# A change to a kernel

A Trainium2 kernel in raw Bass. Each change is traced through the code before it is run; then its result is given, and at the end why.

## The inputs

The reference program's inputs, by name, type and shape:

~~~text
L0_attn_x: float32 [8, 1024, 256]
L0_attn_Wq: float32 [256, 256]
L0_attn_bq: float32 [256]
L0_attn_Wk: float32 [256, 256]
L0_attn_bk: float32 [256]
L0_attn_Wv: float32 [256, 256]
L0_attn_bv: float32 [256]
L0_attn_Wp: float32 [256, 256]
L0_attn_bp: float32 [256]
L0_attn_rel_bias_table: float32 [32, 16]
L0_ffn_col_emb: float32 [16, 256]
L0_ffn_gate_w1: float32 [256, 128]
L0_ffn_gate_b1: float32 [128]
L0_ffn_gate_w2: float32 [128, 16]
L0_ffn_gate_b2: float32 [16]
L0_ffn_W_cols: float32 [16, 256, 64]
L0_ffn_b_cols: float32 [16, 64]
L0_ffn_proj_w: float32 [1024, 256]
L0_ffn_proj_b: float32 [256]
L0_ffn_ln_g: float32 [256]
L0_ffn_ln_b: float32 [256]
~~~

## The kernel

This version passes the check below. Parts that the changes do not touch are left out, as marked.

~~~python
from contextlib import ExitStack
import numpy as np
import concourse.bass as bass
from concourse import mybir
from concourse.alu_op_type import AluOpType as ALU
F32 = mybir.dt.float32
BF16 = mybir.dt.bfloat16
ACT = mybir.ActivationFunctionType
AX = mybir.AxisListType
P = 128
B, T, C = 8, 1024, 256
H, D = 16, 16
GH = 4
NG = H // GH
NT = T // P
CT = 2
CH = CT * P
NC = T // CH
KC = C // P
E = 16
N = 64
EM = E * N // P
BUCKETS = 32
LOWEST = -3.0e38
OFF = -1.0e30
STACK = 6 * D
Q_PARTS = (0, 0, 0, 1, 1, 2)
K_PARTS = (0, 1, 2, 0, 1, 0)
LEAD = NG + 1
HALF = 512
EXTRA = E
QKV = 3 * C + EXTRA
STEPS = [
# ... lines 34 to 37 left out
NS = len(STEPS)
SLOTS = NS * GH
BIASED = [0, 1, 2, 6, 7, 8, 9]
LAST_STEP = (2, NS - 1)
RING = 3
PROBS = 4
SETUP = 2
ROW_TILES = [
# ... lines 46 to 53 left out
EARLY, LATE = range(3), range(3, len(ROW_TILES))
ALL_ROWS = [(h, k) for ks in (EARLY, LATE) for h in range(GH) for k in ks]
ROW_AT = {row: at for at, row in enumerate(ALL_ROWS)}
FIRST_LATE = (0, LATE[0])
PV_AFTER = 8
SPREAD = 4
SHEAR = 3 * P
N_OFF = 512
CHOSEN_STEPS = 8
NORM_STEPS = 5
M_PIECE = 2
C_PIECES = CT * EM // M_PIECE
N_PIECES = 2
BESIDE = {1: [('columns', 3)],
          2: [('widen', None), ('columns', 4)],
          3: [('center', None)],
          4: [('columns', 5)],
          5: [('columns', 6)],
          6: [('columns', 7)],
          7: [('x_turn', None)],
          9: [('y2_stats', None)],
          8: [('ffn_in', None)],
          10: [('skip', None)],
          11: [('qk_begun', 0), ('qk', 0)],
          12: [('load_q', None), ('v', 0)],
          15: [('finish', None), ('qk_begun', 1)],
          16: [('qk', 1)],
          17: [('hidden', None)],
          19: [('keep_rest', None), ('v', 1)],
          21: [('gate', None), ('o_turn', 0)],
          23: [('qk_turn', 0), ('choose', None)],
          25: [('left', 0), ('tie', None), ('middle', 0)],
          24: [('rest_in', None)],
          26: [('choice', None), ('y_turn', 0)],
          28: [('load_k', None), ('project_begun', 0)],
          29: [('project', 0)],
          30: [('qk_turn', 1)],
          31: [('left', 1), ('mask_turn', None)],
          32: [('y_turn', 1)],
          34: [('middle', 1)],
          35: [('project_begun', 1)],
          37: [('project', 1)]}
OPENING = [("stats", None), ("columns", 0), ("columns", 1), ("columns", 2)]
NEURONS = [("neurons", (k, m)) for k in range(EM // N_PIECES) for m in range(N_PIECES)]
FIRST = ["stats", "center", "x_turn", "qk_begun 0", "qk 0", "qk_begun 1", "qk 1", "v 0", "v 1", "hidden", "gate"]
BETWEEN = ["next center", "choose", "next x_turn", "qk_turn 0", "left 0", "middle 0", "later stats", "tie",
           "next qk_begun 0", "next qk 0", "qk_turn 1", "left 1", "choice", "middle 1", "next qk_begun 1", "next qk 1",
           "mask_turn", "next v 0", "next v 1", "next hidden", "next gate"]
FINAL = [stage for stage in BETWEEN if stage.split()[0] not in ("next", "later")]
CLOSING = [("load", None), ("load_v", None), ("neurons", (0, 0)), ("neurons", (0, 1)), ("pv", NS - 1), ("o_out", 1),
           ("neurons", (1, 0)), ("neurons", (1, 1)), ("neurons", (2, 0)), ("shift", None),
           ("neurons", (2, 1)), ("neurons", (3, 0)), ("neurons", (3, 1)), ("o_turn", 1), ("shift_turn", None)]
FRONT = {"stats", "center", "x_turn", "qk_begun", "qk", "v", "hidden", "gate", "choose", "tie", "choice",
         "qk_turn", "mask_turn", "left", "middle"}
FFN = {"ffn_in", "skip", "rest_in", "neurons"}
FFN_LATER = {"columns", "y2_stats", "finish", "keep_rest"}
BANKED = {"x_turn", "qk", "v", "gate", "qk_turn", "mask_turn", "o_turn", "shift_turn",
          "columns", "y_turn", "project"}
PE_TIME = {"score": 2, "pv": 9, "columns": 9, "neurons": 10, "x_turn": 4, "qk": 9, "v": 9, "qk_begun": 9,
           "project_begun": 9, "hidden": 9, "qk_turn": 4, "mask_turn": 2, "o_turn": 4, "y_turn": 4,
           "project": 9}
DVE_TIME = {"score": 2, "center": 7, "qk": 6, "v": 5, "gate": 1, "choose": 3, "tie": 4, "choice": 3,
            "y2_stats": 10, "mask_turn": 3, "left": 6, "o_turn": 6, "project": 6, "finish": 7, "stats": 10}
def with_rows(plan, first, last, rows):
    spare, most = [], 0
    for at, (stage, arg) in enumerate(plan):
        if first <= at < last:
            dve = 8 if (stage, arg) == ("columns", C_PIECES - 1) else DVE_TIME.get(stage, 0)
            most += PE_TIME.get(stage, 0) - dve + (SPREAD if stage == "score" else 0)
        spare.append(most)
    whole, placed, out = max(spare[first:last]), 0, []
    for at, p in enumerate(plan):
        if at == first:
            out += [("row", row) for row in rows[:2]]
            placed = 2
        if at == last:
            out += [("row", row) for row in rows[placed:]]
            placed = len(rows)
        out.append(p)
        while first <= at < last and placed < len(rows) * spare[at] // whole:
            out.append(("row", rows[placed]))
            placed += 1
    return out
NEEDS = {"qk_begun": "x_turn", "qk": "x_turn", "v": "x_turn", "hidden": "x_turn",
         "project_begun": "y_turn", "project": "y_turn",
         "y_turn": "o_turn", "y2_stats": "columns", "choose": "v"}
class Order:
    def __init__(self):
        self.stages, self.banks, self.rings, self.used = [], 0, 0, {}
    def add(self, stage, g, arg=None):
        needs = self.used.get(NEEDS.get(stage))
        if stage in ("left", "middle"):
            needs = self.used["qk_turn", arg]
        if stage == "gate":
            needs = self.used["hidden"]
        if stage == "pv":
            needs = self.used["score", arg]
        self.stages.append((stage, g, arg, self.banks, self.rings, needs))
        ringed = stage in ("score", "neurons", "hidden")
        self.used[stage] = self.rings if ringed else self.banks
        self.used[stage, arg[0] if stage == "score" else arg] = self.used[stage]
        self.banks += stage in BANKED and not (stage == "columns" and arg < C_PIECES - 1)
        self.rings += ringed and not (stage == "neurons" and arg[1] < N_PIECES - 1)
def iteration(batch):
    o = Order()
    for g in range(NG):
        has_front = batch + (g + LEAD) // NC < B
        has_ffn = batch + (g + 2) // NC < B
        has_later = batch + (g + 1) // NC < B
        has_next = not (batch == B - 1 and g == NG - 1)
        has_load = batch < B - 1 or g + 2 < NG
        plan = list(OPENING)
        for i in range(SLOTS):
            s, h = divmod(i, GH)
            plan.append(("score", (s, h)))
            if i >= PV_AFTER and (i - PV_AFTER) % GH == 0:
                done = (i - PV_AFTER) // GH
                plan.append(("pv", done))
                if done == LAST_STEP[0]:
                    plan.append(("o_out", 0))
            plan += [(stage, arg + 2 * (g == 0) if stage in ("y_turn", "project_begun", "project") else arg)
                     for stage, arg in BESIDE.get(i, [])]
        plan += [("pv", s) for s in range((SLOTS - 1 - PV_AFTER) // GH + 1, NS - 1)]
        plan += CLOSING
        def here(stage):
            return (has_front if stage in FRONT else has_ffn if stage in FFN else has_later if stage in FFN_LATER
                    else has_next if stage in ("widen", "shift", "shift_turn")
                    else has_load if stage in ("load_q", "load_k", "load", "load_v")
                    else (g == NG - 1 or (g == 0 and batch > 0)) if stage in ("y_turn", "project_begun", "project")
                    else True)
        plan = [(stage, arg) for stage, arg in plan if here(stage)]
        if has_next:
            plan = with_rows(plan, 0, plan.index(("shift", None)), ALL_ROWS)
        for stage, arg in plan:
            o.add(stage, g, arg)
    if batch == B - 1:
        for k in range(NC // 2, NC):
            o.add("y_turn", NG - 1, k)
            o.add("project_begun", NG - 1, k)
            o.add("project", NG - 1, k)
    return o
def prologue():
    o = Order()
    def add(stage, g):
        stage, *arg = stage.removeprefix("next ").removeprefix("later ").split()
        o.add(stage, g, int(arg[0]) if arg else None)
    def between(g, beside):
        for stage in BETWEEN:
            at = g + {"next": 1, "later": 2}.get(stage.split()[0], 0)
            if at < 0:
                add(stage, at)
            for stage, at, arg in beside.get(stage, []):
                o.add(stage, at, arg)
    for stage in FIRST:
        add(stage, -LEAD)
        if stage == "x_turn":
            o.add("stats", -4)
    between(-5, {})
    between(-4, {"middle 1": [("load_q", -2, None), ("load_k", -2, None)],
                 "next hidden": [("skip", -2, None)]})
    pieces = [[(stage, -2, arg) for stage, arg in NEURONS[k:k + N_PIECES]] for k in range(0, len(NEURONS), N_PIECES)]
    between(-3, {**dict(zip(("next x_turn", "next qk 0", "next qk 1", "next v 1"), pieces)),
                 "middle 1": [("load_q", -1, None), ("load_k", -1, None)], "next gate": [("rest_in", -2, None)]})
    early = len(EARLY) * GH
    rows = [[("row", -1, row) for row in ALL_ROWS[k:k + 2]] for k in range(0, early, 2)]
    between(-2, {**dict(zip(("choose", "left 0", "middle 0", "next qk 1", "next v 1", "next gate"), rows)),
                 "middle 1": [("load", -2, None), ("load_v", -2, None)]})
    plan = [(stage, int(arg[0]) if arg else None) for stage, *arg in map(str.split, FINAL)]
    plan += [("y2_stats", None), ("ffn_in", None), ("load", None), ("widen", None), ("finish", None)]
    plan += [("skip", None), ("load_v", None), ("keep_rest", None), ("rest_in", None)] + NEURONS
    for stage, arg in [("columns", k) for k in range(C_PIECES)]:
        o.add(stage, -1, arg)
    done = early
    for at, (stage, arg) in enumerate(plan):
        o.add(stage, -1, arg)
        upto = early + (len(ALL_ROWS) - early) * (at + 1) // len(plan)
        for row in ALL_ROWS[done:upto]:
            o.add("row", -1, row)
        done = upto
    o.add("shift", -1)
    o.add("shift_turn", -1)
    return o
def layer_kernel(nc, a, out):
    ctx = ExitStack()
    with ctx:
        def sb(name, shape, dt=F32):
            return ctx.enter_context(nc.sbuf_tensor(name, shape, dt))
        def pb(name, shape, dt=F32):
            return ctx.enter_context(nc.psum_tensor(name, shape, dt))
        def sem(name):
            return ctx.enter_context(nc.semaphore(name))
        kept_d = nc.dram_tensor("kept_d", (B, NC, P, 2, CT * C), F32, kind="Internal").ap()
        parts_d = nc.dram_tensor("parts_d", (B, 3, 2 * KC, P, T), BF16, kind="Internal").ap()
        v_d = nc.dram_tensor("v_d", (B, P, NT, C), F32, kind="Internal").ap()
        rest_d = nc.dram_tensor("rest_d", (B, P, NT, C), F32, kind="Internal").ap()
        offsets_d = nc.dram_tensor("offsets_d", (2, H, N_OFF), F32, kind="Internal").ap()
        sheared_d = nc.dram_tensor("sheared_d", (2, H, P, SHEAR), F32, kind="Internal").ap()
# ... lines 251 to 272 left out
        stats = sb("stats", [P, CT, 6])
# ... lines 274 to 280 left out
        skip = again[:, 0, :].rearrange("p (t f) -> p t f", f=C)
        ffn_t = again[:, 1, :].rearrange("p (k n) -> p k n", n=CH)
        def normed(g):
            return (skip, ffn_t) if g == -LEAD else (xn, xn_t)
        rest = sb("rest", [P, CT, C])
        qk = sb("qk", [P, CT, 2 * C])
        rot = sb("rot", [P, CT, 2 * C])
        parts = [sb(f"part{i}", [P, 2 * KC, CH], BF16) for i in range(3)]
        left = sb("left", [P, 2 * KC, P])
# ... lines 290 to 316 left out
        shift = sb("shift", [P, GH * NT])
# ... lines 318 to 342 left out
        bank_drained = [sem(f"bank_drained{i}") for i in range(2)]
# ... lines 344 to 388 left out
        inv_ready = sem("inv_ready")
        rest_in_done = [sem(f"rest_in{i}") for i in range(2)]
        result_out = [sem(f"result_out{i}") for i in range(2)]
        parts_of_run = [prologue(), iteration(0), iteration(1), iteration(B - 2), iteration(B - 1)]
        LOOPS = B - 3
        assert parts_of_run[2].banks % 2 == 0 and parts_of_run[2].rings % RING == 0
        def run(engine, body):
            banks, rings = 0, 0
            for order, b in zip(parts_of_run, (-1, 0, None, B - 2, B - 1)):
                if b is None:
# ... lines 399 to 402 left out
                    banks += LOOPS * order.banks
                    rings += LOOPS * order.rings
                else:
                    body(order.stages, b, (banks // 2 + SETUP, banks % 2), (rings, rings % RING))
                    banks += order.banks
                    rings += order.rings
        def bank_use(bank_n, use):
            return (use + bank_n[1]) % 2, bank_n[0] + (use + bank_n[1]) // 2
        def projected(b, g):
            return b if g == NG - 1 else b - 1
        def chunk_of(b, g):
            n = g + LEAD
            if g < 0:
                return n // NC, n % NC, n
            fb, c = b + n // NC, n % NC
            return fb, c, fb * NC + c
        def ffn_of(b, g, ahead):
            m = g + ahead
            if g < 0:
                return m // NC, m % NC, m
            fb, c = b + m // NC, m % NC
            return fb, c, fb * NC + c
        def next_group(b, g):
            ab, ag = (0, 0) if g < 0 else (b, g + 1) if g + 1 < NG else (b + 1, 0)
            return ab, ag, ab * NG + ag
        def loaded_group(b, g):
            tb, tg = (0, g + 2) if g < 0 else (b, g + 2) if g + 2 < NG else (b + 1, g + 2 - NG)
            return tb, tg, tb * NG + tg
        def wait(eng, s, value):
            if not isinstance(value, int) or value > 0:
                eng.wait_ge(s, value)
        def alone(eng):
            eng.sem_inc(counted, 1)
        block = ctx.enter_context(nc.Block())
        @block.sync
        def _(sp):
            def every(ap1d, n):
                return bass.AP(ap1d.tensor, 0, [[0, P], [1, n]])
            x_v = a["x"].rearrange("b (c t p) f -> b c p t f", c=NC, p=P)
            out_v = out.rearrange("b (c t p) f -> b c p t f", c=NC, p=P)
            def load_x(fb, c):
                wait(sp, xn_ready, fb * NC + c - 1)
                alone(sp)
                sp.dma_start(x[:, c % 2], x_v[fb, c]).then_inc(x_in[c % 2], 16)
# ... lines 447 to 486 left out
            def load_near():
                sp.wait_ge(sheared, 32)
                for r, near in enumerate((near_cols, near_rows)):
                    sp.dma_start(near[:, :, :], bass.AP(sheared_d.tensor, r * H * P * SHEAR + P - r,
                                                        [[SHEAR - 1, P], [P * SHEAR, H], [1, 2 * P]])) \
                        .then_inc(near_in, 16)
            def load_half(tb, tg, part, of, at, stack, landed):
                lanes = slice((tg % 2) * GH * D, (tg % 2 + 1) * GH * D)
                times = slice(part * HALF, (part + 1) * HALF)
                for r in range(2 * 3):
                    src = parts_d[tb, of[r], at + tg // 2, lanes, times].rearrange("(d h) t -> d h t", d=D)
                    sp.dma_start(stack[tg % 2][r * D:(r + 1) * D, :, times], src).then_inc(landed[tg % 2], 16)
            def body(stages, b, bank_n, ring_n):
                for stage, g, arg, banks, rings, needs in stages:
# ... lines 501 to 538 left out
                    elif stage == "v" and arg == 1:
                        sp.wait_ge(v_ready, n * CT + CT)
                        alone(sp)
                        sp.dma_start(v_d[fb, :, c * CT:(c + 1) * CT, :], v[:, :, :]).then_inc(v_out, 16)
                    elif stage == "x_turn":
                        if g > -LEAD:
                            sp.wait_ge(bank_drained[i], use + 2)
                            alone(sp)
                            sp.dma_start(kept_d[fb, c], kept[:, :, :]).then_inc(kept_out, 16)
                        if not isinstance(n, int) or n + 2 < B * NC:
                            load_x(*((fb, c + 2) if c + 2 < NC else (fb + 1, c + 2 - NC)))
                    elif stage == "middle" and arg == 1:
                        for i, ready in enumerate((hi_ready, mid_ready, lo_ready)):
                            sp.wait_ge(ready, n * CT + CT)
                            alone(sp)
                            sp.dma_start(parts_d[fb, i, :, :, c * CH:(c + 1) * CH].rearrange("q p t -> p q t"),
                                         parts[i][:, :, :]).then_inc(parts_out[i], 16)
                        if g == 1 - LEAD:
                            load_near()
                    elif stage == "ffn_in":
                        mb, mc, m = ffn_of(b, g, 2)
                        sp.wait_ge(kept_out, m * 16)
                        alone(sp)
                        wait(sp, moments2_ready, m)
                        alone(sp)
                        sp.dma_start(again[:, :, :], kept_d[mb, mc]).then_inc(kept_in, 16)
                    elif stage == "rest_in":
                        mb, mc, m = ffn_of(b, g, 2)
                        wait(sp, rest_out, m * 16)
                        alone(sp)
                        sp.dma_start(rest[:, :, :], x_v[mb, mc]).then_inc(x_again, 16)
                    elif stage == "keep_rest":
                        mb, mc, m = ffn_of(b, g, 1)
                        sp.wait_ge(rest_all, m + 1)
                        alone(sp)
                        sp.dma_start(rest_d[mb, :, mc * CT:(mc + 1) * CT, :], rest[:, :, :]).then_inc(rest_out, 16)
                    elif stage == "shift_turn":
                        sp.wait_ge(bank_drained[i], use + 2)
                        for r in range(3):
                            sp.dma_start(stack_q[ag % 2][STACK + r:STACK + r + 1].rearrange("r h (q t) -> r (h q) t", t=P),
                                         shift_t[r * GH * NT:(r + 1) * GH * NT, :]).then_inc(shift_in, 16)
                    elif stage == "y_turn" and arg == 0:
                        sp.wait_ge(rest_out, (b + 1) * (NC * 16))
                        for k in range(2):
                            sp.wait_ge(result_out[k], b * (NC // 2 * 16) + 16)
# ... lines 584 to 586 left out
                    elif stage == "project":
                        pb = projected(b, g)
                        sp.wait_ge(bank_drained[i], use + 2)
                        alone(sp)
                        sp.dma_start(out_v[pb, arg], result[:, arg % 2]).then_inc(result_out[arg % 2], 16)
# ... lines 592 to 606 left out
        def _(pool):
# ... lines 608 to 621 left out
            pool.wait_ge(weights_in, LOADS * 16)
            pool.tensor_tensor(b_rest[:, :], b_rest[:, :], skip[:, 0, :], ALU.add).then_inc(rest_bias, 1)
            pool.wait_ge(rest_bias, 1)
            pool.wait_ge(embedded, 4)
            def body(stages, b, bank_n, ring_n):
                for stage, g, arg, banks, rings, needs in stages:
# ... lines 628 to 667 left out
                    elif stage == "skip":
                        mb, mc, m = ffn_of(b, g, 2)
                        wait(pool, kept_in, m * 16)
                        for t in range(CT):
                            ins = pool.tensor_tensor(skip[:, t, :], skip[:, t, :], b_proj[:, :], ALU.add)
                        ins.then_inc(skip_ready, 1)
                    elif stage == "qk":
                        t = arg
                        q4 = qk[:, t, :].rearrange("p (h s e) -> p h s e", s=2, e=D // 2)
                        q5 = qk[:, t, :].rearrange("p (g h s e) -> p g h s e", h=GH, s=2, e=D // 2)
                        r5 = rot[:, t, :].rearrange("p (g s e h) -> p g h s e", h=GH, s=2, e=D // 2)
                        def turned(k):
                            return rotary[:, c * CT + t, k, :].rearrange("p (g h e) -> p g h e", g=1, h=1) \
                                .to_broadcast((P, 2 * NG, GH, D // 2))
                        pool.wait_ge(bank_drained[i], use + 2)
                        wait(pool, hi_ready, n * CT + (t + 1 - CT))
                        pool.tensor_tensor(r5[:, :, :, 0, :], q5[:, :, :, 1, :], turned(2), ALU.mult)
                        pool.tensor_tensor(r5[:, :, :, 1, :], q5[:, :, :, 0, :], turned(1), ALU.mult) \
                            .then_inc(rope_step, 1)
                        pool.wait_ge(rope_step, n * (2 * CT) + (2 * t + 1))
                        pool.tensor_tensor(q4, q4, rotary[:, c * CT + t, 0, :].rearrange("p (h s e) -> p h s e", h=1, s=1)
                                           .to_broadcast((P, 2 * H, 2, D // 2)), ALU.mult).then_inc(rope_step, 1)
                        pool.wait_ge(rope_step, n * (2 * CT) + (2 * t + 2))
                        r4 = rot[:, t, :].rearrange("p (g d h) -> p g h d", h=GH, d=D)
                        pool.tensor_tensor(r4, qk[:, t, :].rearrange("p (g h d) -> p g h d", h=GH, d=D), r4, ALU.add) \
                            .then_inc(rot_ready, 1)
                    elif stage == "rest_in":
                        mb, mc, m = ffn_of(b, g, 2)
                        pool.wait_ge(x_again, (m + 1) * 16)
                        for t in range(CT):
                            ins = pool.tensor_tensor(rest[:, t, :], rest[:, t, :], b_rest[:, :], ALU.add)
                        ins.then_inc(rest_ready, 1)
                    elif stage == "middle":
                        t = arg
                        pool.wait_ge(mid_ready, n * CT + (t + 1))
                        wait(pool, parts_out[2], n * 16)
                        pool.tensor_tensor(parts[2][:, :, t * P:(t + 1) * P], left[:, :, :],
                                           parts[1][:, :, t * P:(t + 1) * P], ALU.subtract).then_inc(lo_ready, 1)
                    elif stage == "widen":
                        pool.wait_ge(v_in_done, gi * 16 + 16)
                        wait(pool, probs_used, (gi - 1) * NS + PROBS)
                        alone(pool)
                        pool.tensor_copy(v_aug[ag % 2][:, :, :, 0:D],
                                         v_in[:, :, :].rearrange("p t (h d) -> p t h d", d=D)) \
                            .then_inc(v_aug_ready, 1)
                    elif stage == "y2_stats":
                        mb, mc, m = ffn_of(b, g, 1)
                        wait(pool, rstd2_ready, m)
                        pool.wait_ge(moments2_ready, m + 1)
# ... lines 717 to 724 left out
        def _(act):
# ... lines 726 to 744 left out
            act.wait_ge(offsets_out, 16)
            def body(stages, b, bank_n, ring_n):
                for stage, g, arg, banks, rings, needs in stages:
                    fb, c, n = chunk_of(b, g)
# ... lines 749 to 770 left out
                    elif stage == "x_turn":
                        act.wait_ge(bank_filled[i], use + 1)
                        wait(act, kept_out, (n - 1) * 16)
                        for t in range(CT):
                            ins = act.activation(normed(g)[1][:, :, t * P:(t + 1) * P],
                                                 bank[:, t * C:(t + 1) * C].rearrange("p (k n) -> p k n", n=P),
                                                 ACT.Copy)
                        ins.then_inc(bank_drained[i], 1)
                    elif stage == "hidden":
                        act.wait_ge(ring_filled, tile_n + 1)
                        act.activation(hid_t[:, :], ring[(rings + ring_n[1]) % RING][:, 0:CH], ACT.Gelu,
                                       bias=b_hid[:, 0:1]).then_inc(ring_drained, 1)
                    elif stage == "gate":
                        act.wait_ge(bank_drained[i], use + 2)
                        act.activation(gate_th[:, :, :], gate_in[:, :, :], ACT.Tanh, scale=0.5) \
                            .then_inc(tanh_ready, 1)
# ... lines 787 to 796 left out
                    elif stage == "middle":
                        t = arg
                        j, turned = bank_use(bank_n, needs)
                        act.wait_ge(bank_drained[j], turned + 2)
                        wait(act, parts_out[1], n * 16)
                        act.activation(parts[1][:, :, t * P:(t + 1) * P], left[:, :, :], ACT.Copy) \
                            .then_inc(mid_ready, 1)
                    elif stage == "mask_turn":
                        act.wait_ge(bank_filled[i], use + 1)
                        act.activation(others_t[:, c, :], bank[0:E, 0:CH], ACT.Copy).then_inc(bank_drained[i], 1)
                    elif stage == "shift_turn":
                        act.wait_ge(bank_filled[i], use + 1)
                        wait(act, shift_in, gi * 48)
                        act.activation(shift_t[:, :], bank[:, :].bitcast(BF16)[0:3 * GH * NT, 0:P], ACT.Copy) \
                            .then_inc(bank_drained[i], 1)
                    elif stage == "neurons" and arg[1] == N_PIECES - 1:
                        if g == -2 and arg[0] == 0:
# ... lines 814 to 820 left out
                    elif stage == "y_turn":
                        act.wait_ge(bank_filled[i], use + 1)
                        for t in range(CT):
                            ins = act.activation(y_t[:, :, t * P:(t + 1) * P],
                                                 bank[:, t * C:(t + 1) * C].rearrange("p (k n) -> p k n", n=P),
                                                 ACT.Copy)
                        ins.then_inc(bank_drained[i], 1)
            run(act, body)
        @block.tensor
        def _(pe):
            pe.wait_ge(weights_in, LOADS * 16)
            pe.wait_ge(filled, FILLS)
            for r in range(2):
                pe.wait_ge(bank_drained[r], 1)
                pe.matmul(bank_pair[r][0:H, :], y2[0:BUCKETS + 1, 0, 0:H], qk[0:BUCKETS + 1, r, :],
                          start=True, stop=True).then_inc(bank_filled[r], 1)
            pe.wait_ge(bank_drained[0], 2)
            pe.wait_ge(embedded, 4)
            for k in range(KC):
# ... lines 840 to 843 left out
            pe.nop().then_inc(bank_filled[1], 1)
            pe.sem_inc(probs_used, PROBS)
            def body(stages, b, bank_n, ring_n):
                for stage, g, arg, banks, rings, needs in stages:
                    fb, c, n = chunk_of(b, g)
                    i, use = bank_use(bank_n, banks)
                    bank = bank_pair[i]
                    tile_n = ring_n[0] + rings
                    ab, ag, gi = next_group(b, g)
                    G = b * NG + g
                    if stage in BANKED | {"qk_begun", "project_begun"} and not (stage == "columns" and arg > 0):
                        pe.wait_ge(bank_drained[i], use + 1)
                    if NEEDS.get(stage) and stage not in ("y2_stats", "choose"):
                        j, needed = bank_use(bank_n, needs)
                        pe.wait_ge(bank_drained[j], needed + 2)
                    if stage == "score":
                        s, h = arg
                        pe.wait_ge(ring_drained, tile_n + 1)
                        if s == 0 and h == 0:
                            pe.wait_ge(shift_in, G * 48 + 48)
                        half, blocks, _ = STEPS[s]
                        for kb, q0, c0 in blocks:
                            w = (half + 1) * HALF - q0
                            ins = pe.matmul(ring[(rings + ring_n[1]) % RING][:, c0:c0 + w],
                                            stack_k[g % 2][:, h, kb * P:(kb + 1) * P],
                                            stack_q[g % 2][:, h, q0:q0 + w], start=True, stop=True)
                        ins.then_inc(ring_filled, 1)
                    elif stage == "pv":
# ... lines 872 to 875 left out
                        if s in (0, LAST_STEP[0] + 1):
                            pe.wait_ge(o_out, b * (2 * NG) + (2 * g + half + 1))
                        pe.wait_ge(ring_drained, ring_n[0] + (needs + (1 + RING)))
                        for kb, q0, c0 in blocks:
                            w = (half + 1) * HALF - q0
# ... lines 881 to 921 left out
                    elif stage == "gate":
                        pe.wait_ge(ring_drained, ring_n[0] + (needs + (1 + RING)))
                        for t in range(CT):
                            ins = pe.matmul(bank[:, t * E:(t + 1) * E], hid_t[:, t * P:(t + 1) * P],
# ... lines 926 to 990 left out
        def _(dve):
# ... lines 992 to 1002 left out
            def each(col):
                return col.rearrange("p (t o) -> p t o", o=1).to_broadcast((P, CT, E))
            def body(stages, b, bank_n, ring_n):
                for stage, g, arg, banks, rings, needs in stages:
# ... lines 1007 to 1050 left out
                    elif stage == "shift":
# ... lines 1052 to 1055 left out
                        step(1)
                        dve.tensor_copy(shift_p[:, 0, :], shift[:, :]).then_inc(shift_step, 1)
                        step(2)
                        dve.tensor_tensor(shift_l[:, 0, :], shift[:, :], shift_p[:, 0, :], ALU.subtract) \
# ... lines 1060 to 1067 left out
                    elif stage == "o_turn":
# ... lines 1069 to 1074 left out
                        dve.tensor_tensor(dst.rearrange("p i (h d) -> p i h d", d=D), o4[:, :, :, 0:D],
                                          inv[:, :, :].rearrange("p i (h o) -> p i h o", o=1)
                                          .to_broadcast((P, 4, GH, D)), ALU.mult).then_inc(bank_drained[i], 1)
                    elif stage == "stats":
                        dve.wait_ge(x_in[c % 2], (fb * (NC // 2) + (c // 2 + 1)) * 16)
# ... lines 1080 to 1089 left out
                    elif stage == "center":
# ... lines 1091 to 1095 left out
                        ins.then_inc(xn_ready, 1)
                    elif stage == "qk":
                        dve.wait_ge(bank_filled[i], use + 1)
                        wait(dve, rot_ready, n * CT + (arg + 1 - CT))
                        dve.tensor_tensor(qk[:, arg, :], bank[:, :], b_qkv[:, 0:2 * C], ALU.add) \
                            .then_inc(bank_drained[i], 1)
                    elif stage == "v":
                        dve.wait_ge(bank_filled[i], use + 1)
                        wait(dve, v_out, n * 16)
                        dve.tensor_tensor(v[:, arg, :], bank[:, 0:C], b_qkv[:, 2 * C:3 * C], ALU.add) \
                            .then_inc(v_ready, 1)
                        dve.wait_ge(norm_step, n * NORM_STEPS + 5)
                        dve.tensor_scalar(like[:, arg, :], bank[:, C:C + E], norm[:, 4, arg:arg + 1], 0.5,
                                          ALU.mult, ALU.add).then_inc(bank_drained[i], 1)
                    elif stage == "gate":
                        dve.wait_ge(bank_filled[i], use + 1)
                        dve.tensor_tensor(gate_in[:, :, :], bank[:, 0:CT * E].rearrange("p (t e) -> p t e", e=E),
                                          b_gate[:, :].rearrange("p (o e) -> p o e", o=1)
                                          .to_broadcast((P, CT, E)), ALU.add).then_inc(bank_drained[i], 1)
                    elif stage == "choose":
                        step = lambda k: dve.wait_ge(chosen, n * CHOSEN_STEPS + k)
                        dve.wait_ge(tanh_ready, n + 1)
                        j, liked = bank_use(bank_n, needs)
                        dve.wait_ge(bank_drained[j], liked + 2)
                        dve.scalar_tensor_tensor(out=logits[:, :, :], in0=gate_th[:, :, :], scalar=0.5,
                                                 in1=like[:, :, :], op0=ALU.mult, op1=ALU.add).then_inc(chosen, 1)
                        step(1)
                        dve.tensor_reduce(top[:, :], logits[:, :, :], AX.X, ALU.max).then_inc(chosen, 1)
                    elif stage == "tie":
                        step = lambda k: dve.wait_ge(chosen, n * CHOSEN_STEPS + k)
                        step(2)
                        dve.tensor_tensor(tied[:, :, :], logits[:, :, :], each(top[:, :]), ALU.is_equal) \
                            .then_inc(chosen, 1)
                        dve.tensor_tensor(below[:, :, :], logits[:, :, :], each(top[:, :]), ALU.subtract) \
                            .then_inc(chosen, 1)
                        step(3)
                        dve.tensor_tensor(ranked[:, :, :], tied[:, :, :],
                                          rank[:, :].rearrange("p (o e) -> p o e", o=1).to_broadcast((P, CT, E)),
                                          ALU.mult).then_inc(chosen, 1)
                    elif stage == "choice":
                        step = lambda k: dve.wait_ge(chosen, n * CHOSEN_STEPS + k)
                        step(5)
                        dve.tensor_reduce(first[:, :], ranked[:, :, :], AX.X, ALU.max).then_inc(chosen, 1)
                        step(6)
                        dve.tensor_tensor(others[:, :, :], ranked[:, :, :], each(first[:, :]), ALU.not_equal) \
                            .then_inc(chosen, 1)
                    elif stage == "mask_turn":
                        dve.wait_ge(share_ready, n + 1)
                        dve.tensor_reduce(total[:, :], shares[:, :, :], AX.X, ALU.add).then_inc(chosen, 1)
                        dve.wait_ge(chosen, n * CHOSEN_STEPS + 8)
                        dve.reciprocal(weight[:, c, :], total[:, :]).then_inc(weight_ready, 1)
                    elif stage == "left":
# ... lines 1148 to 1151 left out
                        dve.tensor_tensor(left[:, :, :], bank[:, :].rearrange("p (q n) -> p q n", n=P),
                                          parts[0][:, :, arg * P:(arg + 1) * P], ALU.subtract) \
                            .then_inc(bank_drained[i], 1)
                    elif stage == "columns" and arg == C_PIECES - 1:
                        dve.wait_ge(bank_filled[i], use + 1)
# ... lines 1157 to 1159 left out
                        for t in range(CT):
                            ins = dve.scalar_tensor_tensor(out=y2[:, t, :], in0=bank[:, t * C:(t + 1) * C],
                                                           scalar=weight[:, mc, t:t + 1], in1=skip[:, t, :],
                                                           op0=ALU.mult, op1=ALU.add)
                        ins.then_inc(bank_drained[i], 1)
                    elif stage == "y2_stats":
                        i, use = bank_use(bank_n, needs)
                        dve.wait_ge(bank_drained[i], use + 2)
                        for t in range(CT):
                            ins = dve.bn_stats(stats2[:, t, :], y2[:, t, :])
                        ins.then_inc(stats2_done, 1)
                        dve.wait_ge(stats2_done, ffn_of(b, g, 1)[2] + 1)
                        alone(dve)
                        for t in range(CT):
# ... lines 1174 to 1183 left out
                    elif stage == "project":
# ... lines 1185 to 1187 left out
                        dve.tensor_tensor(sum_, bank[:, :], sum_, ALU.add) \
                            .then_inc(bank_drained[i], 1)
            run(dve, body)
LOADS = 21
LATE_LOADS = KC + 3
FILLS = 9
_INS = {
# ... lines 1195 to 1226 left out
def kernel(**inputs):
# ... lines 1228 to 1232 left out
    for name, arr in list(given.items()) + list(shape_constants().items()):
        arrays[f"in_{name}_dram"] = arr
        args[name] = nc.dram_tensor(f"in_{name}_dram", arr.shape, mybir.dt.from_np(arr.dtype),
                                    kind="ExternalInput").ap()
    out = nc.dram_tensor("out_0_dram", (B, T, C), F32, kind="ExternalOutput").ap()
# ... lines 1238 to 1241 left out
~~~

## The check

Each version is built for the chip and then run in the instruction-level simulator with its race detector on. The run must end, and the outputs must be finite and agree with the reference within bounds. A version can fail by a data race, a semaphore race, a deadlock, NaN or inf, wrong values, a read of memory that it has not written, or a refusal by the build. The simulator fills memory that was never written with NaN and refuses most reads of bytes that still belong to an earlier tile.

## Change 1, to the kernel above

~~~diff
--- before.py
+++ after.py
@@ -66,34 +66,33 @@
 N_PIECES = 2
 BESIDE = {1: [('columns', 3)],
           2: [('widen', None), ('columns', 4)],
-          3: [('center', None)],
-          4: [('columns', 5)],
+          3: [('keep_rest', None)],
+          4: [('columns', 5), ('choice', None)],
           5: [('columns', 6)],
           6: [('columns', 7)],
           7: [('x_turn', None)],
           9: [('y2_stats', None)],
-          8: [('ffn_in', None)],
-          10: [('skip', None)],
+          8: [('mask_turn', None), ('ffn_in', None)],
+          10: [('skip', None), ('rest_in', None)],
           11: [('qk_begun', 0), ('qk', 0)],
           12: [('load_q', None), ('v', 0)],
-          15: [('finish', None), ('qk_begun', 1)],
+          15: [('qk_begun', 1)],
           16: [('qk', 1)],
           17: [('hidden', None)],
-          19: [('keep_rest', None), ('v', 1)],
+          19: [('v', 1)],
           21: [('gate', None), ('o_turn', 0)],
-          23: [('qk_turn', 0), ('choose', None)],
-          25: [('left', 0), ('tie', None), ('middle', 0)],
-          24: [('rest_in', None)],
-          26: [('choice', None), ('y_turn', 0)],
+          23: [('qk_turn', 0)],
+          25: [('left', 0), ('middle', 0)],
+          26: [('y_turn', 0)],
           28: [('load_k', None), ('project_begun', 0)],
           29: [('project', 0)],
           30: [('qk_turn', 1)],
-          31: [('left', 1), ('mask_turn', None)],
+          31: [('left', 1)],
           32: [('y_turn', 1)],
           34: [('middle', 1)],
           35: [('project_begun', 1)],
           37: [('project', 1)]}
-OPENING = [("stats", None), ("columns", 0), ("columns", 1), ("columns", 2)]
+OPENING = [("columns", 0), ("columns", 1), ("columns", 2)]
 NEURONS = [("neurons", (k, m)) for k in range(EM // N_PIECES) for m in range(N_PIECES)]
 FIRST = ["stats", "center", "x_turn", "qk_begun 0", "qk 0", "qk_begun 1", "qk 1", "v 0", "v 1", "hidden", "gate"]
 BETWEEN = ["next center", "choose", "next x_turn", "qk_turn 0", "left 0", "middle 0", "later stats", "tie",
@@ -102,11 +101,13 @@
 FINAL = [stage for stage in BETWEEN if stage.split()[0] not in ("next", "later")]
 CLOSING = [("load", None), ("load_v", None), ("neurons", (0, 0)), ("neurons", (0, 1)), ("pv", NS - 1), ("o_out", 1),
            ("neurons", (1, 0)), ("neurons", (1, 1)), ("neurons", (2, 0)), ("shift", None),
-           ("neurons", (2, 1)), ("neurons", (3, 0)), ("neurons", (3, 1)), ("o_turn", 1), ("shift_turn", None)]
-FRONT = {"stats", "center", "x_turn", "qk_begun", "qk", "v", "hidden", "gate", "choose", "tie", "choice",
-         "qk_turn", "mask_turn", "left", "middle"}
-FFN = {"ffn_in", "skip", "rest_in", "neurons"}
-FFN_LATER = {"columns", "y2_stats", "finish", "keep_rest"}
+           ("stats", None), ("choose", None), ("neurons", (2, 1)), ("neurons", (3, 0)), ("finish", None),
+           ("neurons", (3, 1)), ("tie", None), ("o_turn", 1), ("shift_turn", None), ("center", None)]
+FRONT = {"x_turn", "qk_begun", "qk", "v", "hidden", "gate", "choose", "tie", "qk_turn", "left", "middle"}
+FRONT_AHEAD = {"stats", "center"}
+FRONT_BEHIND = {"choice", "mask_turn"}
+FFN = {"ffn_in", "skip", "neurons"}
+FFN_LATER = {"columns", "y2_stats", "finish", "rest_in"}
 BANKED = {"x_turn", "qk", "v", "gate", "qk_turn", "mask_turn", "o_turn", "shift_turn",
           "columns", "y_turn", "project"}
 PE_TIME = {"score": 2, "pv": 9, "columns": 9, "neurons": 10, "x_turn": 4, "qk": 9, "v": 9, "qk_begun": 9,
@@ -136,7 +137,7 @@
     return out
 NEEDS = {"qk_begun": "x_turn", "qk": "x_turn", "v": "x_turn", "hidden": "x_turn",
          "project_begun": "y_turn", "project": "y_turn",
-         "y_turn": "o_turn", "y2_stats": "columns", "choose": "v"}
+         "y_turn": "o_turn", "y2_stats": "columns"}
 class Order:
     def __init__(self):
         self.stages, self.banks, self.rings, self.used = [], 0, 0, {}
@@ -176,7 +177,9 @@
         plan += [("pv", s) for s in range((SLOTS - 1 - PV_AFTER) // GH + 1, NS - 1)]
         plan += CLOSING
         def here(stage):
-            return (has_front if stage in FRONT else has_ffn if stage in FFN else has_later if stage in FFN_LATER
+            return (has_front if stage in FRONT
+                    else batch + (g + LEAD + 1) // NC < B if stage in FRONT_AHEAD
+                    else batch + (g + LEAD - 1) // NC < B if stage in FRONT_BEHIND else has_ffn if stage in FFN else has_later if stage in FFN_LATER
                     else has_next if stage in ("widen", "shift", "shift_turn")
                     else has_load if stage in ("load_q", "load_k", "load", "load_v")
                     else (g == NG - 1 or (g == 0 and batch > 0)) if stage in ("y_turn", "project_begun", "project")
@@ -185,7 +188,7 @@
         if has_next:
             plan = with_rows(plan, 0, plan.index(("shift", None)), ALL_ROWS)
         for stage, arg in plan:
-            o.add(stage, g, arg)
+            o.add(stage, g + (stage in FRONT_AHEAD) - (stage in FRONT_BEHIND), arg)
     if batch == B - 1:
         for k in range(NC // 2, NC):
             o.add("y_turn", NG - 1, k)
@@ -213,19 +216,19 @@
                  "next hidden": [("skip", -2, None)]})
     pieces = [[(stage, -2, arg) for stage, arg in NEURONS[k:k + N_PIECES]] for k in range(0, len(NEURONS), N_PIECES)]
     between(-3, {**dict(zip(("next x_turn", "next qk 0", "next qk 1", "next v 1"), pieces)),
-                 "middle 1": [("load_q", -1, None), ("load_k", -1, None)], "next gate": [("rest_in", -2, None)]})
+                 "middle 1": [("load_q", -1, None), ("load_k", -1, None)], "next gate": [("rest_in", -1, None)]})
     early = len(EARLY) * GH
     rows = [[("row", -1, row) for row in ALL_ROWS[k:k + 2]] for k in range(0, early, 2)]
     between(-2, {**dict(zip(("choose", "left 0", "middle 0", "next qk 1", "next v 1", "next gate"), rows)),
                  "middle 1": [("load", -2, None), ("load_v", -2, None)]})
-    plan = [(stage, int(arg[0]) if arg else None) for stage, *arg in map(str.split, FINAL)]
+    plan = [(stage, int(arg[0]) if arg else None) for stage, *arg in map(str.split, FINAL) if stage not in FRONT_BEHIND]
     plan += [("y2_stats", None), ("ffn_in", None), ("load", None), ("widen", None), ("finish", None)]
-    plan += [("skip", None), ("load_v", None), ("keep_rest", None), ("rest_in", None)] + NEURONS
+    plan += [("skip", None), ("load_v", None), ("stats", None)] + NEURONS + [("center", None)]
     for stage, arg in [("columns", k) for k in range(C_PIECES)]:
         o.add(stage, -1, arg)
     done = early
     for at, (stage, arg) in enumerate(plan):
-        o.add(stage, -1, arg)
+        o.add(stage, 0 if stage in FRONT_AHEAD else -1, arg)
         upto = early + (len(ALL_ROWS) - early) * (at + 1) // len(plan)
         for row in ALL_ROWS[done:upto]:
             o.add("row", -1, row)
@@ -412,13 +415,13 @@
             return b if g == NG - 1 else b - 1
         def chunk_of(b, g):
             n = g + LEAD
-            if g < 0:
+            if isinstance(b, int) and b < 0:
                 return n // NC, n % NC, n
             fb, c = b + n // NC, n % NC
             return fb, c, fb * NC + c
         def ffn_of(b, g, ahead):
             m = g + ahead
-            if g < 0:
+            if isinstance(b, int) and b < 0:
                 return m // NC, m % NC, m
             fb, c = b + m // NC, m % NC
             return fb, c, fb * NC + c
@@ -563,12 +566,12 @@
                         alone(sp)
                         sp.dma_start(again[:, :, :], kept_d[mb, mc]).then_inc(kept_in, 16)
                     elif stage == "rest_in":
-                        mb, mc, m = ffn_of(b, g, 2)
+                        mb, mc, m = ffn_of(b, g, 1)
                         wait(sp, rest_out, m * 16)
                         alone(sp)
                         sp.dma_start(rest[:, :, :], x_v[mb, mc]).then_inc(x_again, 16)
                     elif stage == "keep_rest":
-                        mb, mc, m = ffn_of(b, g, 1)
+                        mb, mc, m = ffn_of(b, g, 0)
                         sp.wait_ge(rest_all, m + 1)
                         alone(sp)
                         sp.dma_start(rest_d[mb, :, mc * CT:(mc + 1) * CT, :], rest[:, :, :]).then_inc(rest_out, 16)
@@ -692,7 +695,7 @@
                         pool.tensor_tensor(r4, qk[:, t, :].rearrange("p (g h d) -> p g h d", h=GH, d=D), r4, ALU.add) \
                             .then_inc(rot_ready, 1)
                     elif stage == "rest_in":
-                        mb, mc, m = ffn_of(b, g, 2)
+                        mb, mc, m = ffn_of(b, g, 1)
                         pool.wait_ge(x_again, (m + 1) * 16)
                         for t in range(CT):
                             ins = pool.tensor_tensor(rest[:, t, :], rest[:, t, :], b_rest[:, :], ALU.add)
@@ -853,7 +856,7 @@
                     G = b * NG + g
                     if stage in BANKED | {"qk_begun", "project_begun"} and not (stage == "columns" and arg > 0):
                         pe.wait_ge(bank_drained[i], use + 1)
-                    if NEEDS.get(stage) and stage not in ("y2_stats", "choose"):
+                    if NEEDS.get(stage) and stage != "y2_stats":
                         j, needed = bank_use(bank_n, needs)
                         pe.wait_ge(bank_drained[j], needed + 2)
                     if stage == "score":
@@ -1115,8 +1118,6 @@
                     elif stage == "choose":
                         step = lambda k: dve.wait_ge(chosen, n * CHOSEN_STEPS + k)
                         dve.wait_ge(tanh_ready, n + 1)
-                        j, liked = bank_use(bank_n, needs)
-                        dve.wait_ge(bank_drained[j], liked + 2)
                         dve.scalar_tensor_tensor(out=logits[:, :, :], in0=gate_th[:, :, :], scalar=0.5,
                                                  in1=like[:, :, :], op0=ALU.mult, op1=ALU.add).then_inc(chosen, 1)
                         step(1)
~~~

### Trace

1. The hunks in order.
- `BESIDE`/`OPENING`: `keep_rest` to slot 3, `choice` to 4, `mask_turn` to 8, `rest_in` to 10. `stats`, `center`, `choose`, `tie` and `finish` leave the slots.
- `CLOSING`: receives `stats`, `choose`, `finish`, `tie`, `center`.
- Stage sets: `FRONT_AHEAD` (g+1) and `FRONT_BEHIND` (g-1) are new. `rest_in` joins `FFN_LATER`, and `keep_rest` is in no set.
- `NEEDS` loses `choose`, and `here` and `o.add` shift g.
- Prologue: `rest_in` at -1, no `choice`/`mask_turn` for -1, no `keep_rest`, new `stats`/`center` at g=0.
- `chunk_of`/`ffn_of` test b instead of g.
- SP and Pool `rest_in` use ahead 1, `keep_rest` ahead 0 (`rest`, `x_again`, `rest_out`, `rest_all`).
- PE's exclusion of `choose` goes. DVE `choose` loses its wait on `bank_drained`.

2. Chunk numbers. In the prologue b = -1, so `center` at g=0 gives n = 5, (fb, c) = (1, 1). In iteration 0, `choice` at g=-1 gives n = 4, fb = 0+1, c = 0. For g=4 of batch b, n = 9 locally, so fb = b+2, c = 1, the same chunk as g=0 of batch b+1. A symbolic b fails `isinstance(b, int)` and takes the second branch, which is right. `next_group(b, -1)` would answer (0, 0), but the printed `choice` and `mask_turn` code uses only c and n.

3. Does every chunk get each stage once? Ahead: the prologue covers chunks 0..5, then iteration 0, g=0 does 6. The last is batch 6, g=1: 6 + 7//4 = 7, chunk 31. At g=2, 6 + 8//4 = 8 stops it. Behind: the prologue covers 0..3, iteration 0 g=0 does 4, and batch 6 g=3 does 6 + 7//4 = 7, chunk 31. Batch 7 g=0 gives 8 and stops. No chunk is missing or doubled.

4. Is the shared bank of `columns` broken? `self.banks` advances only at piece 7, now still slot 6. Between pieces 0 and 7 stand `widen`, `keep_rest` and `choice`, none in `BANKED`. `mask_turn` at slot 8 comes after. For the ring, between `neurons (2, 0)` and `(2, 1)` come `shift`, `stats`, `choose`, and between `(3, 0)` and `(3, 1)` comes `finish`. None is ringed. A steady iteration holds the same banked and ringed stages as before, so parity and the modulo 3 stand.

5. The `rest` buffer. Prologue: `rest_in` at -1, m = 0, waits for nothing; `finish` at -1 is m = 0. Iteration 0, g=0: `keep_rest` m = 0 waits `rest_all` 1 and brings `rest_out` to 16. `rest_in` m = 1 waits `rest_out` 16, then loads; Pool waits `x_again` 32 and adds. `finish` m = 1 is in the closing. The load can therefore not overtake the store. A middle group, b=3 g=2, has keep m = 14 reaching 240 and load m = 15 waiting 240. At the end, batch 7 g=2 has finish m = 31, and g=3 has keep m = 31 reaching 512, with `rest_in` excluded. The body of `finish` is left out, but its m is unchanged.

6. Does `y_turn` 0 still find all of `rest_d`? SP waits `(b + 1) * (NC * 16)` at slot 26 of g=3. At slot 3 of that group `keep_rest` has m = 4b+3, so the count reaches exactly (4b+4)*16. The store is issued earlier on SP, and it waits only on the previous group's `finish`. There is no cycle. Every next increment follows `rest_in`'s wait for the full previous count, so separate stores do not blend in this semaphore.

7. SP stalls. At slot 8 `ffn_in` waits `moments2_ready` m for g+2, supplied by `y2_stats` of slot 9, which depends on `columns` and not on the waiting SP DMA. `rest_in` at slot 10 waits only for the earlier store. Pool waits for `x_again` before `qk`; that load needs no later Pool work. No cycle is seen.

8. `x`. `stats` n+1 in the closing needs the load issued at `x_turn` n-1, one group earlier. For n = 5, the DVE wait is (1*2+0+1)*16 = 48, met by chunks 1, 3, 5; chunk 5 was requested at `x_turn` n = 3. `load_x` for n+2 at `x_turn` n waits `xn_ready` n+1, now already given by the previous closing.

9. `xn` and norm. `center` n+1 overwrites `xn` after the closing, while PE transposes chunk n at slot 7 and SP stores `kept`. Its own guards are left out; they take n from the chunk, and chunk order is kept: in the prologue, `x_turn` -1 issues the store before `center` 0. DVE reads `norm[:, 4, ...]` in `v` at slots 12 and 19, ahead of `stats` n+1, so new norm values follow from a DVE instruction queued behind those reads.

10. The removed wait: who orders `like` before `choose`? Its write ends in `.then_inc(bank_drained[i], 1)` of `v`, no longer waited. `choose` waits `tanh_ready` n+1. ACT's tanh waits `bank_drained` use+2 of `gate`, raised by the DVE `gate_in` addition, which is queued after both `like` writes. The Trainium skill's PSUM page makes VectorE's queue strict FIFO, and its Vector page warns that a same-engine read after write needs a semaphore or an intervening operation. Here both stand: the `gate_in` addition intervenes, its completion passes through ACT, and the code elsewhere puts one increment on the last of a pair of writes. The `like` write precedes that instruction in the pipeline, so the read is ordered.

11. The `chosen` chain. `choose` gives 1, 2; `tie` 3, 4, 5; `choice` waits 5 and 6 and gives 6, 7; `mask_turn` gives 8. The order choose, tie, (next group) choice, mask, choose keeps each count at n*8+k. The prologue ends with chunk 4 at 37, and slot 4 of group 0 waits 4*8+5 = 37, then 38. Next `choose` (n = 5) starts from 40.

12. Overwrites of `others`, `others_t`, `weight`. `choice` n+1 writes `others` after PE's transpose of n; DVE has meanwhile waited for `bank_filled` of later PE work such as `qk`. For chunks 30 and 31, chunk 31's front stages in batch 6 g=2 stand between. `mask_turn` in group g writes slot g%4, held by chunk g; `columns` for m = g ran in group g-1, and `neurons` for that chunk earlier. The new entry, chunk g+4, is first read by `neurons` in group g+2. So both directions close.

13. `y2` for `finish`. It is rewritten by `columns` 7 at slot 6 of the next group, after `finish` in DVE order, and `y2_stats` of the next chunk comes later still. `with_rows` still ends before `shift`; `whole` stays positive since the first `columns` gives 9, and all rows are placed by `last`.

14. Weighing. No fault found. The riskiest access is the read of `like` in `choose` without its own wait, closed by `dve.wait_ge(tanh_ready, n + 1)` through the gate drain. The remaining doubt lies in the left-out bodies of `center`, `finish` and `stats`. The forecast is a pass.

Verdict before the run: it passes the check (chance of passing: 82 in 100).

### Result

The version passed the check. It also gave the right result on a Trainium2 chip.

## Why change 1 passed

A near version deadlocked:

~~~text
DeadlockException: Deadlock detected!
simulate(): machine quiescent with 48 timeline(s) still parked — deadlock:
  core 0 I-13531: parked on SemWait { wait: SyncWait { sync_type: semaphore, id: 116, ant_name: Some("ring_filled"), wait_mode: sem_ge_imm, wait_value: Some(39), wait_reg: None }, receive_overhead_ns: 7 }
  core 0 I-2141: parked on SemWait { wait: SyncWait { sync_type: semaphore, id: 129, ant_name: Some("kept_in"), wait_mode: sem_ge_imm, wait_value: Some(32), wait_reg: None }, receive_overhead_ns: 35 }
[cut]
~~~

From that version to this one:

~~~diff
--- before.py
+++ after.py
@@ -72,4 +72,5 @@
           6: [('columns', 7)],
           7: [('x_turn', None)],
+          9: [('y2_stats', None)],
           8: [('mask_turn', None), ('ffn_in', None)],
           10: [('skip', None), ('rest_in', None)],
@@ -100,5 +101,5 @@
 FINAL = [stage for stage in BETWEEN if stage.split()[0] not in ("next", "later")]
 CLOSING = [("load", None), ("load_v", None), ("neurons", (0, 0)), ("neurons", (0, 1)), ("pv", NS - 1), ("o_out", 1),
-           ("neurons", (1, 0)), ("neurons", (1, 1)), ("neurons", (2, 0)), ("shift", None), ("y2_stats", None),
+           ("neurons", (1, 0)), ("neurons", (1, 1)), ("neurons", (2, 0)), ("shift", None),
            ("stats", None), ("choose", None), ("neurons", (2, 1)), ("neurons", (3, 0)), ("finish", None),
            ("neurons", (3, 1)), ("tie", None), ("o_turn", 1), ("shift_turn", None), ("center", None)]
~~~

The easiest place to break is the in-order SP queue. At slot 8, `ffn_in` runs `wait(sp, moments2_ready, m)` with m = g+2. That count is reached only by the same group's `y2_stats`, whose chunk is g+1. This version keeps `9: [('y2_stats', None)]`, and its inputs come from `columns` piece 7 at slot 6, so DVE reaches it without the waiting DMA.

The near version moves `y2_stats` behind `("shift", None)`. In iteration 0, g=0, SP needs `moments2_ready` 2, while the prologue supplied 1. Pool's `skip` has m = 2 and waits `kept_in` 32. The prologue's one `ffn_in` gave 16, so the message's "kept_in ... Some(32)" fits exactly. Pool's `qk` for chunk 5 stands behind `skip`, so its rotation is never made. Likely PE then stops at `qk_turn` 0, whose lines are left out. DVE never reaches the closing `y2_stats`, and later score tiles stay unfilled, which fits the parked `ring_filled` 39.

The rule comes from the code: a wait early in one in-order stream may not need a stage that other streams reach only after that stream's later work. The message confirms the block.

The trace in hindsight. Step 7 decided it: `moments2_ready` is "supplied by `y2_stats` of slot 9, which depends on `columns` and not on the waiting SP DMA". That is the edge the near version breaks. Recounting agrees: `chosen` 37 after the prologue, `rest_out` 240 at b=3 g=2 and 512 at the end, `x_in` 48 for chunk 5. Steps 5, 8 and 9 rested partly on left-out bodies of `finish`, `stats` and `center`. The simulator pass settles those doubts for the checker, and the right chip result supports them there. The removed `like` wait of step 10 also ran clean under the race detector.

To carry over. When stages of a multi-engine software pipeline are moved between early slots and the closing, take each wait in an in-order queue, find the stage that supplies its exact count in the same group, and check that this stage can be reached without anything queued behind the wait.
